# A change to a kernel

A Trainium2 kernel in raw Bass. Each change is traced through the code before it is run; then its result is given, and at the end why.

## The inputs

From the reference program:

~~~python
kernel_name = 'mk_macaron_d1_jaxref_r8_a09fb3'
_drawn_inputs = setup_inputs
def setup_inputs(seed: int=0):
    np.random.seed(seed)
    _w = jnp.asarray
    def _L0_attn_setup():
        import jax, jax.numpy as jnp
        import numpy as np
        HIDDEN = 256
        HEADS = 16
        HEAD_DIM = HIDDEN // HEADS
        NEG = -10000000000.0
        key = jax.random.key(seed)
        k1, k2, k3 = jax.random.split(key, 3)
        x = jax.random.normal(k1, (2, 256, HIDDEN), dtype=jnp.float32)
        w_qkv = jax.random.normal(k2, (HIDDEN, 3 * HIDDEN), dtype=jnp.float32) / np.sqrt(HIDDEN)
        w_out = jax.random.normal(k3, (HIDDEN, HIDDEN), dtype=jnp.float32) / np.sqrt(HIDDEN)
        return {'x': x, 'w_qkv': w_qkv, 'w_out': w_out}
    _L0_attn_in = _L0_attn_setup()
    def _L0_ffn_setup():
        import jax, jax.numpy as jnp
        import numpy as np
        B, S, H, E, I, TOPK = (1, 128, 256, 16, 128, 2)
        SCALE = 1.0
        key = jax.random.key(seed)
        k0, k1, k2, k3 = jax.random.split(key, 4)
        hidden_states = jax.random.normal(k0, (B, S, H), dtype=jnp.float32)
        gate_w = jax.random.normal(k1, (E, H), dtype=jnp.float32) * 0.02
        gate_up_proj = jax.random.normal(k2, (E, H, 2 * I), dtype=jnp.float32) / np.sqrt(H)
        down_proj = jax.random.normal(k3, (E, I, H), dtype=jnp.float32) / np.sqrt(I)
        return {'hidden_states': hidden_states, 'gate_w': gate_w, 'gate_up_proj': gate_up_proj, 'down_proj': down_proj}
    _L0_ffn_in = _L0_ffn_setup()
    _d = {'L0_attn_x': _L0_attn_in['x'], 'L0_attn_w_qkv': _L0_attn_in['w_qkv'], 'L0_attn_w_out': _L0_attn_in['w_out'], 'L0_ffn_gate_w': _L0_ffn_in['gate_w'], 'L0_ffn_gate_up_proj': _L0_ffn_in['gate_up_proj'], 'L0_ffn_down_proj': _L0_ffn_in['down_proj']}
    _x0 = _d['L0_attn_x']
    _d['L0_attn_x'] = jax.random.normal(jax.random.fold_in(jax.random.key(seed), 1), (16, 256, 256), dtype=_x0.dtype)
    del _x0
    return _d
def setup_inputs(seed=0):
    import zlib
    import numpy as np
    out = dict(_drawn_inputs(seed))
    spreads = {}
    factors = {}
    for name, (base, spread) in spreads.items():
        noise = np.random.default_rng([zlib.crc32(name.encode()), seed]).standard_normal(out[name].shape)
        drawn = base * np.exp(spread * noise) if base else spread * noise
        out[name] = jnp.asarray(drawn.astype(out[name].dtype))
    for name, factor in factors.items():
        out[name] = (out[name] * factor).astype(out[name].dtype)
    return out
~~~

## The kernel

This version passes the check below. Parts that the changes do not touch are left out, as marked.

~~~python
import concourse.bass as bass
from concourse import mybir
from contextlib import ExitStack
F32 = mybir.dt.float32
BF16 = mybir.dt.bfloat16
F16 = mybir.dt.float16
U32 = mybir.dt.uint32
I32 = mybir.dt.int32
ALU = mybir.AluOpType
ACT = mybir.ActivationFunctionType
AX = mybir.AxisListType
P = 128
def macaron_block(nc, x_in, w_qkv, w_out, gate_w, gate_up, down, out):
    B, S, H = x_in.shape
    NT = B * S // P
# ... lines 16 to 18 left out
    TOPK = 2
    EW = 32
    NE_T = B * S * TOPK // P + E
    RING = 4
# ... lines 23 to 25 left out
    CUT = (0, 16, 28, NT)
    CLASSES = len(CUT) - 1
    WIDE = [CUT[a + 1] - CUT[a] for a in range(CLASSES)]
    CLASS = [slice(CUT[a], CUT[a + 1]) for a in range(CLASSES)]
    SHARED_T = NE_T - E
    SURE_0 = (CUT[1] * P * TOPK - E * (P - 1)) // P
    SURE_1 = (CUT[2] * P * TOPK - E * (P - 1) - E * P) // P // RING * RING
    ORDER = list(range(SURE_1)) + list(range(SHARED_T, NE_T)) + list(range(SURE_1, SHARED_T))
    DONE_0 = CUT[1] * TOPK + E
    DONE_1 = CUT[2] * TOPK + E
# ... lines 36 to 48 left out
    HEADS, D = 16, H // 16
    NEG = -1e30
    SLOTS = 7
# ... lines 52 to 56 left out
    G = HEADS // 4
    COUNTED = CUT[1] // 2 + 4
# ... lines 59 to 64 left out
    with ctx:
# ... lines 66 to 110 left out
        top = [sb(f"top{k}", [P, NT]) for k in range(TOPK)]
# ... lines 112 to 115 left out
        wsum = sb("wsum", [P, NT])
        wrec = sb("wrec", [P, NT])
        weight = sb("weight", [P, NT, TOPK])
# ... lines 119 to 159 left out
        BUFS = 3
        ROWS = SLOTS * D
# ... lines 162 to 165 left out
        qT, kT = ([(shared[:, (2 * a + i) * half:(2 * a + i + 1) * half] if i < 2 else spare[:, a * half:(a + 1) * half])
                   .bitcast(BF16).rearrange("p (h n) -> p h n", h=HEADS) for i in range(BUFS)] for a in range(2))
        TWO_ONES = 1.0 + 127.0 / 2 ** 16
        kT_words = [(shared[:, (2 + i) * half:(3 + i) * half] if i < 2 else spare[:, half:2 * half])[ROWS // 32 * 32:P, :]
                    for i in range(BUFS)]
# ... lines 171 to 175 left out
        nmaxT = sb("nmaxT", [3 * HEADS, S], BF16)
# ... lines 177 to 208 left out
        row_places = [gathered_rows[:, t % RING, :, :] for t in range(CUT[1])]
# ... lines 210 to 217 left out
        class Table:
            pass
        table = []
        for a in range(CLASSES):
# ... lines 222 to 234 left out
            tb.counts = (region[9] if a == 0 else source_bank[:, n:2 * n]).rearrange("p (e t) -> p e t", e=E)
# ... lines 236 to 255 left out
        last_names = ("agg_ready", "root_step", "root_ready", "gate_done", "gated",
                      "logits_ready", "picks_ready", "counts_done", "counts_ready", "seg_step", "seg_ready", "slots_ready", "passed_ready",
                      "passed_transposed", "eid_ready", "row_ready", "ids_ready", "xe_transposed", "xeT_ready", "gu_done", "silu_ready",
                      "idx_ready", "hid_ready", "weights_ready", "down_done", "ye_ready", "x_done")
        at = {n: sem(f"{n}_at") for n in (
# ... lines 261 to 263 left out
            "nmax_ready", "nmax_transposed", "nmaxT_ready", "maxed", "scoreT_done", "exp_ready", "masked", "pv_done",
# ... lines 265 to 273 left out
        scattered = [sem(f"scattered{a}") for a in range(1, CLASSES)]
# ... lines 275 to 301 left out
        def chain(dve, ins):
            count[0] += 1
            n = count[0]
            ins.then_inc(step, 1)
            yield
            dve.wait_ge(step, n)
        def exists(j):
            return not isinstance(j, int) or 0 <= j < NE_T
        block = ctx.enter_context(nc.Block())
        FETCH, MIX, MOMENTS, ROOT, NORM, Q, K, V = "fetch", "mix", "moments", "root", "norm", "q", "k", "v"
        HI_Q, HI_K, LEFT_Q, LEFT_K = "hi q", "hi k", "left q", "left k"
        MID_Q, MID_K, LOW_Q, LOW_K = "mid q", "mid k", "low q", "low k"
        SCORE, MAX, T, MASK, PV, UN, TR, PR = "score", "max", "scoreT", "mask", "pv", "untranspose", "transpose", "project"
        STATS, AGG, ROOT_L, ROW_L, GATE, ODDS = "stats", "agg", "root l", "row l", "gate", "odds"
        COUNT, PASSED, CC, ROUTE, SCATTER = "count", "passed", "cc", "route", "scatter"
        PE_TURN = [(-1, SCORE, 3), (-2, PASSED, 0), (-2, T, 5), (-2, T, 6), (-1, SCORE, 4), (-2, PV, 0), (-1, SCORE, 5),
                   (-2, T, 7), (-2, T, 8), (-1, SCORE, 6), (-2, T, 9), (0, COUNT, 0), (-2, COUNT, 1), (-1, SCORE, 7), (-2, PV, 1),
                   (-2, T, 10), (-2, T, 11), (-1, SCORE, 8), (-1, SCORE, 9), (-2, PV, 2), (0, V, 0), (-2, PV, 3),
                   (-1, SCORE, 10), (1, NORM, 0), (-1, SCORE, 11), (-2, UN, 0), (-2, UN, 1), (1, Q, 0), (-1, MAX, 0), (-2, TR, 0), (1, K, 0),
# ... lines 321 to 328 stand in the diff
                    (19, LEFT_Q, 0), (16, PR, 0), (16, PR, 1), (18, SCORE, 0), (16, STATS, 0), (18, SCORE, 1), (16, AGG, 0), (18, SCORE, 2),
                    (16, ROUTE, 5), (18, SCORE, 3), (19, LEFT_K, 0), (16, ROUTE, 6), (18, SCORE, 4), (16, ROUTE, 7), (18, SCORE, 5), (19, LOW_Q, 0),
                    (18, SCORE, 6)]
        POOL_TURN = [(8, FETCH, 2), (3, MASK, 10), (3, MASK, 11), (8, FETCH, 3), (7, ROOT, 0), (9, FETCH, 0), (4, SCATTER, 0), (4, SCATTER, 1),
                     (4, SCATTER, 2), (4, SCATTER, 3), (4, SCATTER, 4), (4, SCATTER, 5), (4, SCATTER, 6), (4, MASK, 1), (4, MASK, 2),
                     (3, ROOT_L, 0), (4, SCATTER, 7), (4, MASK, 4), (4, MASK, 5), (9, FETCH, 1), (4, SCATTER, 8), (4, MASK, 7), (4, MASK, 8),
                     (4, SCATTER, 9)]
        SP_TURN = [(0, HI_Q, 0), (0, MID_Q, 0), (0, LOW_Q, 0), (0, HI_K, 0), (0, MID_K, 0), (0, LOW_K, 0), (-1, MAX, 0)]
        def batches(steps, part):
            for i in range(-max(o for o, _, _ in steps), B - min(o for o, _, _ in steps)):
                for o, kind, n in steps:
                    if 0 <= i + o < B:
                        part(kind, n, i + o)
        bankA, bankB, bankC = bank[5], bank[6], bank[7]
        OF = {Q: 0, HI_Q: 0, LEFT_Q: 0, MID_Q: 0, LOW_Q: 0, K: 1, HI_K: 1, LEFT_K: 1, MID_K: 1, LOW_K: 1}
        SLOT_OF = {HI_Q: (0, 3, 4), MID_Q: (1, 5), LOW_Q: (2, 6), HI_K: (0, 5, 6), MID_K: (1, 3), LOW_K: (2, 4)}
        def after(eng, s, n):
            if n > 0:
                eng.wait_ge(s, n)
        def score_of(n):
            return (0, 4 * n, 4) if n < G else (1, 2 * (n - G), 2)
        def scoreT_of(n):
            g, i = n // 3, n % 3
            return (0, 4 * g + 2 * i, 2) if i < 2 else (1, 4 * g, 4)
        def attn_gather(pool, b, n):
            t, j = b * 2 + n // TOPK, n % TOPK
            r = t % RING
            if j == 0:
                after(pool, at["mixed"], t - RING + 1)
            results = grouped[0:DONE * P, :] if t < EARLY else grouped
            nc.gpsimd.indirect_dma_start(got[r][j], None, results, bass.IndirectOffsetOnAxis(slot[:, t, j:j + 1], 0))\
                .then_inc(at[f"gathered{r}"], 16)
        def attn_root(pool, b):
            pool.wait_ge(at["var_ready"], b + 1)
            ts = slice(2 * b, 2 * b + 2)
            nc.gpsimd.tensor_tensor(rstd[:, ts], var[:, ts], minus_half[:, 0:2], ALU.pow).then_inc(at["rstd_ready"], 1)
# ... lines 365 to 372 stand in the diff
            nc.gpsimd.tensor_tensor(rstd[:, ts], var[:, ts], minus_half[:, 0:2], ALU.pow).then_inc(l["root_step"], 1)
            pool.wait_ge(l["root_step"], b + 1)
            nc.gpsimd.tensor_tensor(offset[:, ts], mean[:, ts], rstd[:, ts], ALU.mult).then_inc(l["root_ready"], 1)
        def write_ids(t):
            return nc.gpsimd.tensor_copy(row_places[t][:, :, H:H + 1].bitcast(U32), ids[:, t, :].unsqueeze(2)).then_inc(l["ids_ready"], 1)
        def ids_of(pool, t):
            pool.wait_ge(l["row_ready"], t + 1)
            write_ids(t)
        def scatter(t, k, signal):
            a = sum(t >= c for c in CUT[1:-1])
# ... lines 383 to 402 stand in the diff
            pool.wait_ge(l["seg_step"], a + 1)
            nc.gpsimd.memset(table[a].seg[:, :, 0:1], 0.0).then_inc(l["seg_ready"], 1)
        def attn_pool(pool):
            pool.wait_ge(first_block["ye_ready"], NE_T)
            segments(0)
            segment_starts(pool, 0)
            for cut, first_id, wide in zip(CUT, ID_0, WIDE):
                nc.gpsimd.iota(ids[:, cut:cut + wide, :], [[TOPK * P, wide], [1, TOPK]], base=first_id, channel_multiplier=TOPK).then_inc(const_step, 1)
            def part(kind, n, b):
                if kind == FETCH and b > 1:
                    if 2 * b == EARLY and n == 0:
                        for r in range(RING):
                            pool.wait_ge(ye_stored[r], stores(NE_T))
                    attn_gather(pool, b, n)
                if kind == ROOT and b > 0:
                    attn_root(pool, b)
                if kind == ROOT_L and b < B - 1:
                    root_l(pool, b)
                    if 2 * b + 2 == CUT[2]:
# ... lines 422 to 429 stand in the diff
                    pool.sem_inc(pool_turn, 1)
                    m = (pr1 if second else pr0)[g % 2][:, :, 0:P]
                    nc.gpsimd.affine_select(out=m, in_=m, compare_op=ALU.is_ge, fill=0.0, base=0,
                                            pattern=[[0, 4], [1, P]], channel_multiplier=-1).then_inc(at["masked"], 1)
            batches(POOL_TURN, part)
# ... lines 435 to 447 stand in the diff
                    i = {HI_Q: 0, HI_K: 0, MID_Q: 1, MID_K: 1, LOW_Q: 2, LOW_K: 2}[kind]
                    after(sp, at[ready[kind] if kind in ready else "low_ready"], 2 * b + x + 1)
                    after(sp, at["scoreT_done"], 3 * G * (b - BUFS + 1))
                    if b < BUFS:
                        after(sp, at["ones_set"], RING + 1)
                        for r in range(RING):
                            sp.wait_ge(ye_stored[r], stores(NE_T))
                    for slot_no in SLOT_OF[kind]:
                        dst = (qT, kT)[x][b % BUFS][slot_no:ROWS:SLOTS, :, :]
                        sp.dma_start(dst.rearrange("d (h e) n -> d h (e n)", e=2), parts[:, x, i, :])\
                            .then_inc(at[("stacked_q", "stacked_k")[x]], 16)
            batches(SP_TURN, part)
        def count_class(pe, a, dst):
# ... lines 461 to 468 left out
        def attn_tensor(pe):
# ... lines 470 to 473 left out
            def part(kind, n, b):
                if kind == NORM:
# ... lines 476 to 495 left out
                elif kind == COUNT:
                    if b == B - 1:
                        after(pe, at["v_ready"], B)
                        count_class(pe, 1, bank[6])
                elif kind == PASSED:
                    if b == B - 1:
                        after(pe, at["v_ready"], B)
# ... lines 503 to 515 left out
                elif kind == V:
# ... lines 517 to 522 left out
                elif kind == SCORE:
                    u, h0, nh = score_of(n)
                    if n == 0:
                        after(pe, at["stacked_q"], 16 * SLOTS * (b + 1))
                        after(pe, at["stacked_k"], 16 * SLOTS * (b + 1))
                        after(pe, at["nmaxT_ready"], b)
                    if n == 1:
                        pe.wait_ge(l["gated"], min(b + 2, B))
                    after(pe, at["max_ready"], 3 * G * b + n - 1)
                    dst, w = bank[3 + n % 2], P * (u + 1)
                    q, k = qT[b % BUFS], kT[b % BUFS]
                    for i in range(nh):
                        nc.tensor.matmul(dst[:, i * w:(i + 1) * w], q[0:ROWS, h0 + i, u * P:(u + 1) * P], k[0:ROWS, h0 + i, 0:w],
# ... lines 536 to 545 left out
                elif kind == T:
                    kt, h0, nh = scoreT_of(n)
                    if n == 0:
                        after(pe, at["maxed"], 16 * (b + 1))
# ... lines 550 to 553 left out
                    else:
                        after(pe, at["exp_ready"], 3 * G * b + n - 2)
                    dst, w = bank[n % 3], S - kt * P
                    q, k = qT[b % BUFS], kT[b % BUFS]
                    for i in range(nh):
                        h = h0 + i
                        last = nc.tensor.matmul(dst[:, i * w:(i + 1) * w], k[0:ROWS + 3, h, kt * P:(kt + 1) * P],
                                                q[0:ROWS + 3, h, kt * P:S], start=(i == 0), stop=(i == nh - 1),
                                                skip_group_check=True)
                    last.then_inc(at["scoreT_done"], 1)
                elif kind == PV:
                    after(pe, at["masked"], 2 * G * b + 2 * n + 2)
                    after(pe, at["oT_ready"], G * b + n)
# ... lines 567 to 577 left out
                elif kind == UN:
                    after(pe, at["oT_ready"], G * (b + 1))
                    after(pe, at["exp_ready"], 3 * G * b + 10 + n)
                    for g in range(G):
                        last = nc.tensor.transpose(bank[n][:, g * P:(g + 1) * P], oT[:, g, n * P:(n + 1) * P], ident[:, :])
                    last.then_inc(at["o_transposed"], 1)
                elif kind == TR:
                    after(pe, at["att_ready"], 2 * b + n + 1)
                    if n:
                        after(pe, at["exp_ready"], 3 * G * (b + 1))
# ... lines 588 to 597 left out
        def make_row(act):
# ... lines 599 to 601 left out
            if RING <= t < CUT[1]:
                act.wait_ge(at[f"gathered{t % RING}"], landed_rows(t - RING))
            elif t == 0:
                act.wait_ge(at["mixed"], NT)
            elif t == CUT[1]:
                act.wait_ge(at["stacked_q"], 16 * SLOTS * B)
                act.wait_ge(at["stacked_k"], 16 * SLOTS * B)
                act.wait_ge(at["low_ready"], 2 * B)
                act.wait_ge(at["qk_done"], 2 * B)
                act.wait_ge(at["scoreT_done"], 3 * G * (B - 2))
            elif t == CUT[1] + 7:
                act.wait_ge(at["pv_done"], G * B)
            elif t == CUT[1] + 11:
                act.wait_ge(at["o_transposed"], 2 * B)
            elif t >= CUT[2]:
# ... lines 617 to 624 stand in the diff
        def odds(act, b):
            act.wait_ge(l["root_step"], b + 1)
            for u in range(2):
                t = 2 * b + u
                last = nc.scalar.activation(prob[:, t, :], prob[:, t, :], ACT.Exp, scale=rstd[:, t:t + 1])
            last.then_inc(l["logits_ready"], 1)
        def middle_of(act, kind, b):
            x = OF[kind]
            after(act, at["left_ready"], 2 * b + x + 1)
            nc.scalar.copy(parts[:, x, 1, :], left[:, x, :]).then_inc(at["mid_ready"], 1)
        def attn_scalar(act):
            def part(kind, n, b):
                if kind == GATE:
                    if b == 0:
# ... lines 639 to 645 left out
                elif kind == ODDS:
                    if b < B - 1:
                        odds(act, b)
                elif kind == CC:
# ... lines 650 to 652 left out
                elif kind == ROW_L:
                    make_rows(act, n, b)
                elif kind == NORM:
# ... lines 656 to 663 left out
                elif kind in (MID_Q, MID_K):
                    if (kind, b) != (MID_Q, 0):
                        middle_of(act, kind, b)
                elif kind == V:
                    after(act, at["v_done"], b + 1)
                    after(act, at["pv_done"], G * (b - 1))
                    nc.scalar.copy(v_sb[b % 2][:, :, :, 0:D], bankB[:, :].rearrange("p (u h d) -> p u h d", u=2, d=D))\
                        .then_inc(at["v_ready"], 1)
                elif kind == PV:
                    after(act, at["pv_done"], G * b + n + 1)
                    nc.scalar.copy(oT[:, n, :], bankC[:, n % 2 * S:(n % 2 + 1) * S]).then_inc(at["oT_ready"], 1)
                elif kind == MAX:
                    after(act, at["nmax_transposed"], b + 1)
                    after(act, at["maxed"], 16 * b)
                    nc.scalar.copy(nmaxT[:, :], bank[3][:, :].bitcast(BF16)[0:3 * HEADS, 0:S]).then_inc(at["nmaxT_ready"], 1)
                elif kind == T:
                    kt, h0, nh = scoreT_of(n)
                    g = n // 3
                    after(act, at["scoreT_done"], 3 * G * b + n + 1)
                    if n % 3 == 0:
                        after(act, at["pv_done"], G * b + g - 1)
# ... lines 685 to 697 left out
        def route(dve, a):
            ts, wide, tb = CLASS[a], WIDE[a], table[a]
            dve.wait_ge(l["logits_ready"], CUT[a + 1] // 2)
            ranked = prob[:, ts, :]
            yield from chain(dve, nc.vector.tensor_scalar(ranked, ranked, 1.0, None, ALU.add))
            yield from chain(dve, nc.vector.reciprocal(ranked, ranked))
            for j in range(TOPK):
                yield from chain(dve, nc.vector.tensor_reduce(top[j][:, ts], ranked, AX.X, ALU.max))
                yield from chain(dve, nc.vector.tensor_tensor(tb.eq, ranked, over_e(top[j], ts), ALU.is_equal))
                yield from chain(dve, nc.vector.tensor_tensor(tb.cand, tb.eq, rev[:, :].unsqueeze(1).broadcast_to([P, wide, E]), ALU.mult))
                yield from chain(dve, nc.vector.tensor_reduce(first[:, ts], tb.cand, AX.X, ALU.max))
                yield from chain(dve, nc.vector.tensor_tensor(tb.pick[j], tb.cand, over_e(first, ts), ALU.is_equal))
                if j == 0:
                    yield from chain(dve, nc.vector.scalar_tensor_tensor(out=tb.rest, in0=tb.pick[0], scalar=-2.0, in1=prob[:, ts, :],
# ... lines 712 to 722 stand in the diff
            else:
                dve.wait_ge(l["counts_done"], a + 1)
            dve.wait_ge(l["seg_ready"], a + 1)
            yield from chain(dve, nc.vector.tensor_tensor_scan(flat(tb.cum), flat(tb.seg), flat(tb.counts), 0.0, ALU.mult, ALU.add))
            total = tb.cum[:, :, wide - 1]
            if a == 0:
                nc.vector.tensor_copy(upto[0], total)
                nc.vector.tensor_copy(tally[:, 0, :], total)
            elif a == 1:
                nc.vector.tensor_tensor(upto[1], total, upto[0], ALU.add)
                nc.vector.tensor_tensor(tally[:, 0, :], total, upto[0], ALU.add)
            else:
                nc.vector.scalar_tensor_tensor(out=tally[:, 0, :], in0=total, scalar=float(P - 1), in1=upto[1], op0=ALU.add, op1=ALU.add)
            yield from chain(dve, nc.vector.tensor_tensor(tb.slot_e, tb.cum, tb.counts, ALU.subtract))
# ... lines 737 to 793 left out
            nc.vector.tensor_scalar(slot[:, ts, :], slot_f[:, ts, :], -1.0, float(NE_T * P - 1), ALU.mult, ALU.add).then_inc(l["slots_ready"], 1)
            known = (1, 3, 4)[a] * E
            yield from chain(dve, nc.vector.tensor_scalar(past[0:SHARED_T, 0:known], flat(end)[0:SHARED_T, 0:known], place[0:SHARED_T, :],
                                                          None, ALU.is_le))
            if a > 0:
                dve.wait_ge(l["passed_transposed"], a)
            nc.vector.tensor_reduce(passed[0:SHARED_T, :], past[0:SHARED_T, 0:known], AX.X, ALU.add).then_inc(l["passed_ready"], 1)
            if a == 1:
                nc.vector.tensor_tensor(ahead_of, upto[1], threshold, ALU.subtract)
                nc.vector.tensor_tensor(spread, begin[:, 2, :], full[1], ALU.subtract)
                nc.vector.tensor_scalar(extra, full[0], 1.0, None, ALU.add)
                yield from chain(dve, nc.vector.tensor_tensor(start, full[1], ntile[:, 2, :], ALU.add))
                yield from chain(dve, nc.vector.tensor_tensor(start, start, extra, ALU.max))
                nc.vector.scalar_tensor_tensor(out=from_rest, in0=start, scalar=float(P), in1=threshold, op0=ALU.mult, op1=ALU.subtract)
# ... lines 808 to 813 stand in the diff
            dve.wait_ge(l["passed_transposed"], a + 1)
            if a == 0:
                nc.vector.tensor_scalar(eid[:, SURE_1:SURE_1 + E], rev[0:1, :], -1.0, float(E), ALU.mult, ALU.add)
# ... lines 817 to 822 stand in the diff
                attn_part(dve, kind, 0, b)
            routing = [route(dve, a) for a in range(2)]
            counted = [False]
            def advance(b, n):
                if not counted[0] or (b, n) >= (COUNTED - 2, 4):
# ... lines 828 to 851 stand in the diff
                half_mixed = []
                for u in range(2):
                    t = b * 2 + u
                    r = t % RING
                    after(dve, at[f"gathered{r}"], 16 * TOPK * (t // RING + 1))
                    half_mixed.append(mark(nc.vector.scalar_tensor_tensor(out=mix[:, u, :], in0=got[r][0][:, 0:H], scalar=weight[:, t, 0:1],
                                                                          in1=x_sb[:, t, :], op0=ALU.mult, op1=ALU.add)))
                for u in range(2):
                    t = b * 2 + u
                    dve.wait_ge(step, half_mixed[u])
                    nc.vector.scalar_tensor_tensor(out=x_sb[:, t, :], in0=got[t % RING][1][:, 0:H], scalar=weight[:, t, 1:2],
                                                   in1=mix[:, u, :], op0=ALU.mult, op1=ALU.add).then_inc(at["mixed"], 1)
            elif kind == MOMENTS:
# ... lines 865 to 873 left out
            elif kind == NORM:
# ... lines 875 to 890 left out
            elif kind == SCORE:
                u, h0, nh = score_of(n)
                after(dve, at["score_done"], 3 * G * b + n + 1)
                nc.vector.tensor_reduce(mx[:, u, h0:h0 + nh], bank[3 + n % 2][:, :].rearrange("p (h k) -> p h k", h=nh),
                                        AX.X, ALU.max).then_inc(at["max_ready"], 1)
            elif kind == MAX:
                after(dve, at["max_ready"], 3 * G * (b + 1))
# ... lines 898 to 904 left out
            elif kind == UN:
                after(dve, at["o_transposed"], 2 * b + n + 1)
                o = bank[n][:, :].rearrange("p (h d) -> p h d", d=VW)
                link(dve, nc.vector.reciprocal(rsum[:, n, :], o[:, :, D]))
# ... lines 909 to 954 left out
        def last_sync(sp):
            def load(j):
                p = j % PLACES_X
                if j == 0:
                    sp.wait_ge(at["scoreT_done"], 3 * G * B)
                    for r in range(RING):
                        sp.wait_ge(at[f"gathered{r}"], landed_rows(CUT[1] - RING + r))
                elif j == SURE_0:
                    sp.wait_ge(scattered[0], 16 * TOPK * WIDE[1])
                elif j == SURE_1:
                    sp.wait_ge(scattered[1], 16 * TOPK * WIDE[2])
# ... lines 966 to 972 left out
            def load_results(t):
                a = sum(t >= c for c in CUT[1:-1])
                if t == CUT[a]:
# ... lines 976 to 978 left out
                    store(t - LATE)
                first_row = ID_0[a] + (t - CUT[a]) * TOPK * P
                sp.dma_start(late[:, t % LATE, :, :], returned[first_row:first_row + TOPK * P, :].rearrange("(p k) h -> p k h", k=TOPK)).then_inc(late_loaded[t % LATE], 16)
            loaded = 0
            for j in range(NE_T):
                load(j)
                while loaded < NT and j >= BLEND_FROM + AHEAD - 1 and (loaded < LATE or j >= blended_by[loaded - LATE] + AHEAD):
                    load_results(loaded)
                    loaded += 1
            for t in range(loaded, NT):
                load_results(t)
            for t in range(NT - LATE, NT):
                store(t)
# ... lines 992 to 1015 stand in the diff
                into = returned if j < DONE_0 else returned[0:ID_0[0], :] if j < DONE_1 else returned[0:ID_0[1], :]
                nc.gpsimd.indirect_dma_start(into, bass.IndirectOffsetOnAxis(idx[:, j:j + 1], 0), yl[j % PLACES_Y], None)\
                    .then_inc(yl_returned[j % PLACES_Y], 16)
# ... lines 1019 to 1025 stand in the diff
            if j in (0, SURE_0, SURE_1 + E):
                eng.wait_ge(l["eid_ready"], (0, SURE_0, SURE_1 + E).index(j) + 1)
        def last_tensor(pe):
            expert = [pe.alloc_register(f"expert{r}_l") for r in range(RING)]
            def read_expert(j):
                wait_for_expert(pe, j)
                pe.reg_load(expert[j % RING], eid[0:1, j:j + 1])
            def transpose_in(j):
                u = j % 2
                p, loads = j % PLACES_X, j // PLACES_X + 1
                if j < 2:
                    pe.wait_ge(at["x_done"], 2 * B - 1 + j)
                pe.wait_ge(xl_loaded[p], 16 * loads)
                for c in range(HC):
# ... lines 1040 to 1060 left out
            for j in range(NE_T + 1):
# ... lines 1062 to 1069 left out
                else:
                    count_class(pe, 2, bank[4])
                    pe.wait_ge(at["left_ready"], 2 * B)
# ... lines 1073 to 1075 left out
        def last_scalar(act):
            expert = [act.alloc_register(f"weight{r}_l") for r in range(2)]
# ... lines 1078 to 1091 left out
                read_expert(j)
                weights_in(j)
            read_expert(2)
            odds(act, B - 1)
            nc.scalar.preload_act_table(ACT.Silu)
            evac_in(0)
            for j in range(NE_T):
                u = j % 2
                if j > 0 and rows_made[0] < NT:
                    make_row(act)
                if j + 1 < NE_T:
                    evac_in(j + 1)
                act.wait_ge(l["gu_done"], j + 1)
                nc.scalar.activation(silu[:, u, :], bank[2 + u][:, 0:I], ACT.Silu).then_inc(l["silu_ready"], 1)
# ... lines 1106 to 1112 stand in the diff
                    dve.wait_ge(l["silu_ready"], j + 1)
                    nc.vector.tensor_tensor(hid[:, u, :], bank[2 + u][:, I:2 * I], silu[:, u, :], ALU.mult).then_inc(l["hid_ready"], 1)
                    nc.vector.tensor_copy(idx[:, j:j + 1], xl[j % PLACES_X][:, H:H + 1].bitcast(U32)).then_inc(l["idx_ready"], 1)
                if j > 0:
                    p = (j - 1) % PLACES_Y
                    dve.wait_ge(l["down_done"], j)
                    if j > PLACES_Y:
                        dve.wait_ge(yl_returned[p], returns(p, j - 1))
                    nc.vector.tensor_copy(yl[p], bank[6 + (j - 1) % 2][:, 0:H]).then_inc(l["ye_ready"], 1)
            def combine(t):
                r = t % LATE
                stored_first = stores(NE_T) if r < RING else kept(r - RING, len(range(r - RING, ROUNDS, BACK)))
                dve.wait_ge(late_loaded[r], stored_first + 16 * (t // LATE + 1))
                link(dve, nc.vector.scalar_tensor_tensor(out=mix[:, t % 2, :], in0=late[:, t % LATE, 0, :], scalar=weight[:, t, 0:1],
                                                         in1=x_sb[:, t, :], op0=ALU.mult, op1=ALU.add))
                nc.vector.scalar_tensor_tensor(out=x_sb[:, t, :], in0=late[:, t % LATE, 1, :], scalar=weight[:, t, 1:2],
                                               in1=mix[:, t % 2, :], op0=ALU.mult, op1=ALU.add).then_inc(l["x_done"], 1)
            tiles, since = 0, 0
            for reached in route(dve, 2):
                if reached == "counts" or tiles and since == 5:
                    expert_tile(tiles)
# ... lines 1134 to 1139 stand in the diff
                expert_tile(j)
                if j == EXPERTS_AT:
                    experts_of(dve, 2)
                if j in blended_by:
                    combine(combined)
                    combined += 1
            for t in range(combined, NT):
                combine(t)
        @block.sync
        def _(sp):
            step_ = NT // LOADS
            sp.dma_start(x_sb[:, 0:RING, :], x_tiles[:, 0:RING, :]).then_inc(x_begun, 16)
            sp.dma_start(x_sb[:, RING:step_, :], x_tiles[:, RING:step_, :]).then_inc(x_loaded[0], 16)
            for c in range(1, LOADS):
# ... lines 1154 to 1192 left out
        def _(pool):
# ... lines 1194 to 1362 left out
        def _(pe):
# ... lines 1364 to 1375 left out
        def first_scalar(act):
# ... lines 1377 to 1418 left out
            expert = [act.alloc_register(f"weight{r}_f") for r in range(2)]
# ... lines 1420 to 1468 left out
        def _(act):
# ... lines 1470 to 1491 left out
        def first_vector(dve):
# ... lines 1493 to 1544 left out
            def choose(h):
# ... lines 1546 to 1548 left out
                for j in range(TOPK):
                    link(dve, nc.vector.tensor_reduce(top[j][:, ts], src[:, ts, :], AX.X, ALU.max))
                    link(dve, nc.vector.tensor_tensor(eq[:, ts, :], src[:, ts, :], over_e(top[j], ts), ALU.is_equal))
# ... lines 1552 to 1562 left out
                link(dve, nc.vector.tensor_tensor(wsum[:, ts], top[0][:, ts], top[1][:, ts], ALU.add))
                link(dve, nc.vector.reciprocal(wrec[:, ts], wsum[:, ts]))
                for j in range(TOPK):
                    nc.vector.scalar_tensor_tensor(out=weight[:, ts, j], in0=top[j][:, ts], scalar=0.5, in1=wrec[:, ts],
# ... lines 1567 to 1693 left out
            attn_part(dve, NORM, 0, 0)
            expert_round(NK - 1, range(RING, RING + 1))
        @block.vector
        def _(dve):
            dve.wait_ge(gw_loaded, 16)
            link(dve, nc.vector.tensor_reduce(gw_mean, gw_sb, AX.X, ALU.add))
            link(dve, nc.vector.tensor_scalar(gw_mean, gw_mean, -1.0 / H, None, ALU.mult))
            nc.vector.tensor_scalar(gw_centred, gw_sb, gw_mean, -1.0, ALU.add, ALU.mult).then_inc(gw_ready, 1)
            dve.wait_ge(gate_made, 1)
            dve.wait_ge(consts, CONSTS)
            nc.vector.memset(gwT[:, :, E:EW], 0.0)
            nc.vector.memset(eid[:, NE_T:NE_T + 4], 0)
            nc.vector.tensor_copy(lane_h[:, :], lane[:, :]).then_inc(halves_ready, 1)
            nc.vector.tensor_copy(tile_h[:, :], tile_no[:, :]).then_inc(halves_ready, 1)
            nc.vector.tensor_copy(token_h[:, :, :], token[:, :].unsqueeze(2).broadcast_to([P, NT, TOPK])).then_inc(halves_ready, 1)
            nc.vector.tensor_copy(gwT_centred, bank[7][:, HC * E:2 * HC * E].rearrange("p (c e) -> p c e", e=E))
# ... lines 1710 to 1717 stand in the diff
    import concourse.bacc as _bacc
    from concourse.bass_utils import run_bass_kernel_spmd as _run
    nc = _bacc.Bacc("TRN2", target_bir_lowering=False, num_devices=1)
    arrays, args = {}, []
    for name in _INS:
        a = _np.ascontiguousarray(inputs[name])
        arrays[f"in_{name}_dram"] = a
        args.append(nc.dram_tensor(f"in_{name}_dram", a.shape, mybir.dt.from_np(a.dtype), kind="ExternalInput").ap())
    shape = arrays["in_L0_attn_x_dram"].shape
    args.append(nc.dram_tensor("out_0_dram", shape, F32, kind="ExternalOutput").ap())
    macaron_block(nc, *args)
    r = _run(nc, [arrays], core_ids=[0])
    return r.results[0]["out_0_dram"]
~~~

## The check

Each version is built for the chip and then run in the instruction-level simulator with its race detector on. The run must end, and the outputs must be finite and agree with the reference within bounds. A version can fail by a data race, a semaphore race, a deadlock, NaN or inf, wrong values, a read of memory that it has not written, or a refusal by the build. The simulator fills memory that was never written with NaN and refuses most reads of bytes that still belong to an earlier tile.

## Change 1, to the kernel above

~~~diff
--- before.py
+++ after.py
@@ -321,8 +321,8 @@
                    (1, GATE, 0), (-2, TR, 1), (-2, PR, 0), (-2, PR, 1), (0, SCORE, 0), (-1, T, 0), (0, SCORE, 1), (-1, T, 1),
                    (-1, T, 2), (-1, T, 3), (0, SCORE, 2), (-1, T, 4)]
         ACT_TURN = [(12, MID_Q, 0), (12, HI_K, 0), (10, T, 0), (10, T, 1), (10, T, 2), (10, T, 3), (10, ROW_L, 1), (10, T, 4),
-                    (10, T, 5), (10, T, 6), (10, PV, 0), (10, T, 7), (10, T, 8), (10, ROW_L, 2), (10, PV, 1), (10, T, 9),
-                    (9, ODDS, 0), (10, T, 10), (12, CC, 0), (10, T, 11), (10, PV, 2), (12, MID_K, 0), (10, PV, 3), (12, V, 0), (13, NORM, 0),
+                    (10, T, 5), (10, T, 6), (10, PV, 0), (9, ODDS, 0), (10, T, 7), (10, T, 8), (10, ROW_L, 2), (10, PV, 1), (10, T, 9),
+                    (10, T, 10), (12, CC, 0), (10, T, 11), (10, PV, 2), (12, MID_K, 0), (10, PV, 3), (12, V, 0), (13, NORM, 0),
                     (10, ROW_L, 3), (11, MAX, 0), (13, HI_Q, 0), (10, TR, 0), (10, TR, 1), (13, GATE, 0), (10, ROW_L, 4)]
         DVE_TURN = [(16, ROUTE, 0), (17, SCORE, 7), (20, MIX, 0), (17, SCORE, 8), (16, ROUTE, 1), (17, SCORE, 9), (18, LOW_K, 0), (20, MOMENTS, 0),
                     (16, ROUTE, 2), (17, SCORE, 10), (16, ROUTE, 3), (17, SCORE, 11), (16, UN, 0), (17, MAX, 0), (16, UN, 1), (16, ROUTE, 4), (20, NORM, 0),
@@ -365,8 +365,8 @@
             pool.wait_ge(at["rstd_ready"], b + 1)
             nc.gpsimd.tensor_tensor(mean[:, ts], var[:, ts], rstd[:, ts], ALU.mult).then_inc(at["deviation_ready"], 1)
         l = last_block
-        SCATTER_FROM = 13
-        scattered_first = [0]
+        SCATTER_FROM, PLACED_AT = 12, 9
+        scattered_rows = [0]
         def root_l(pool, b):
             ts = slice(2 * b, 2 * b + 2)
             pool.wait_ge(l["agg_ready"], b + 1)
@@ -383,20 +383,19 @@
             target = grouped[0:(NE_T - (0, SURE_0, SURE_1)[a]) * P, :]
             nc.gpsimd.indirect_dma_start(target, bass.IndirectOffsetOnAxis(slot[:, t, k:k + 1], 0), row_places[t][:, k, :], None)\
                 .then_inc(signal, 16)
-        def scatter_first(pool):
-            t, k = scattered_first[0] // TOPK, scattered_first[0] % TOPK
-            if t >= CUT[1]:
-                return
-            scattered_first[0] += 1
+        def scatter_next(pool):
+            t, k = scattered_rows[0] // TOPK, scattered_rows[0] % TOPK
+            scattered_rows[0] += 1
             if t == 0 and k == 0:
                 pool.wait_ge(const_step, 7 + CLASSES)
                 ids_of(pool, 0)
-                pool.wait_ge(l["slots_ready"], 1)
             if k == 0:
+                if t in CUT:
+                    pool.wait_ge(l["slots_ready"], CUT.index(t) + 1)
                 pool.wait_ge(l["ids_ready"], t + 1)
-            elif t + 1 < CUT[1]:
+            elif t + 1 < NT:
                 ids_of(pool, t + 1)
-            scatter(t, k, at[f"gathered{t % RING}"])
+            scatter(t, k, at[f"gathered{t % RING}"] if t < CUT[1] else scattered[0 if t < CUT[2] else 1])
         def segments(a):
             nc.gpsimd.memset(table[a].seg, 1.0).then_inc(l["seg_step"], 1)
         def segment_starts(pool, a):
@@ -422,8 +421,8 @@
                         pool.wait_ge(at["scoreT_done"], 3 * G * (B - 2))
                         segments(1)
                         segment_starts(pool, 1)
-                if kind == SCATTER and b >= SCATTER_FROM:
-                    scatter_first(pool)
+                if kind == SCATTER and b >= SCATTER_FROM and not (b == B - 1 and n < PLACED_AT and scattered_rows[0] >= TOPK * CUT[1]):
+                    scatter_next(pool)
                 if kind == MASK:
                     g, second = n // 3, n % 3 == 2
                     after(pool, at["exp_ready"], 3 * G * b + n + 1)
@@ -435,13 +434,13 @@
         def attn_sync(sp):
             def part(kind, n, b):
                 if kind == MAX:
+                    after(sp, at["nmaxT_ready"], b + 1)
+                    after(sp, at["scoreT_done"], 3 * G * (b - BUFS + 1))
+                    sp.dma_start(qT[b % BUFS][ROWS:ROWS + 3, :, :], nmaxT[:, :]).then_inc(at["maxed"], 16)
                     if b == B - 2:
                         sp.wait_ge(l["slots_ready"], 1)
                         for g in range(0, E, 4):
                             sp.dma_start(wd_sb[:, g:g + 4, :], down[g:g + 4].rearrange("e i h -> i e h")).then_inc(wd_loaded, 16)
-                    after(sp, at["nmaxT_ready"], b + 1)
-                    after(sp, at["scoreT_done"], 3 * G * (b - BUFS + 1))
-                    sp.dma_start(qT[b % BUFS][ROWS:ROWS + 3, :, :], nmaxT[:, :]).then_inc(at["maxed"], 16)
                 else:
                     x = OF[kind]
                     ready = {HI_Q: "hi_ready", HI_K: "hi_ready", MID_Q: "mid_ready", MID_K: "mid_ready"}
@@ -617,8 +616,10 @@
                 act.wait_ge(at[f"gathered{t % RING}"], landed_rows(CUT[1] - RING + t % RING))
             nc.scalar.activation(row_places[t][:, :, 0:H], x_sb[:, t, :].unsqueeze(1).broadcast_to([P, TOPK, H]), ACT.Identity,
                                  scale=rstd[:, t:t + 1], bias=offset[:, t:t + 1]).then_inc(l["row_ready"], 1)
-        ROWS_AT = {(SCATTER_FROM - 1, 1): 1, (SCATTER_FROM - 1, 2): 1, (SCATTER_FROM - 1, 3): 1, (SCATTER_FROM - 1, 4): 1, (SCATTER_FROM, 1): 1, (SCATTER_FROM, 2): 1, (SCATTER_FROM, 3): 2, (SCATTER_FROM, 4): 1,
-                   (SCATTER_FROM + 1, 1): 1, (SCATTER_FROM + 1, 2): 1, (SCATTER_FROM + 1, 3): 2, (SCATTER_FROM + 1, 4): 1, (SCATTER_FROM + 2, 1): 1, (SCATTER_FROM + 2, 2): 1, (SCATTER_FROM + 2, 3): 4, (SCATTER_FROM + 2, 4): 3}
+        ROWS_AT = {(SCATTER_FROM - 1, 1): 1, (SCATTER_FROM - 1, 2): 1, (SCATTER_FROM - 1, 3): 1, (SCATTER_FROM - 1, 4): 1,
+                   (SCATTER_FROM, 1): 1, (SCATTER_FROM, 2): 1, (SCATTER_FROM, 3): 2, (SCATTER_FROM, 4): 1,
+                   (SCATTER_FROM + 1, 1): 1, (SCATTER_FROM + 1, 2): 1, (SCATTER_FROM + 1, 3): 2, (SCATTER_FROM + 1, 4): 1,
+                   (B - 2, 1): 1, (B - 2, 2): 1, (B - 2, 3): 1, (B - 2, 4): 1, (B - 1, 1): 1, (B - 1, 2): 1, (B - 1, 3): 2, (B - 1, 4): 1}
         def make_rows(act, n, b):
             for _ in range(ROWS_AT.get((b, n), 0)):
                 make_row(act)
@@ -712,11 +713,6 @@
                                                                          op0=ALU.mult, op1=ALU.add))
                     ranked = tb.rest
             nc.vector.tensor_tensor(picks[:, ts, :], tb.pick[0], tb.pick[1], ALU.add).then_inc(l["picks_ready"], 1)
-            yield from chain(dve, nc.vector.tensor_tensor(wsum[:, ts], top[0][:, ts], top[1][:, ts], ALU.add))
-            yield from chain(dve, nc.vector.reciprocal(wrec[:, ts], wsum[:, ts]))
-            for j in range(TOPK):
-                nc.vector.scalar_tensor_tensor(out=weight[:, ts, j], in0=top[j][:, ts], scalar=0.5, in1=wrec[:, ts],
-                                               op0=ALU.mult, op1=ALU.mult)
             yield "counts"
             if a == 0:
                 dve.wait_ge(l["counts_ready"], 1)
@@ -808,6 +804,12 @@
                 yield from chain(dve, nc.vector.tensor_tensor(from_mixed, spread, full[0], ALU.add))
                 nc.vector.scalar_tensor_tensor(out=from_mixed, in0=from_mixed, scalar=float(P), in1=mixed_at, op0=ALU.mult, op1=ALU.subtract)
                 yield from chain(dve, nc.vector.tensor_tensor(spread, spread, start, ALU.add))
+            yield "placed"
+            yield from chain(dve, nc.vector.tensor_tensor(wsum[:, ts], top[0][:, ts], top[1][:, ts], ALU.add))
+            yield from chain(dve, nc.vector.reciprocal(wrec[:, ts], wsum[:, ts]))
+            for j in range(TOPK):
+                nc.vector.scalar_tensor_tensor(out=weight[:, ts, j], in0=top[j][:, ts], scalar=0.5, in1=wrec[:, ts],
+                                               op0=ALU.mult, op1=ALU.mult)
         def experts_of(dve, a):
             tiles = (slice(0, SURE_0), slice(SURE_0, SURE_1), slice(SURE_1, SHARED_T))[a]
             places = (slice(0, SURE_0), slice(SURE_0, SURE_1), slice(SURE_1 + E, NE_T))[a]
@@ -817,6 +819,10 @@
             link(dve, nc.vector.tensor_copy(eid_all[:, tiles], passed_l[a][:, tiles]))
             nc.vector.tensor_scalar(eid[:, places], eid_all[:, tiles], E - 1, None, ALU.bitwise_and).then_inc(l["eid_ready"], 1)
         ROUTE_FROM, BEFORE_LAST = (CUT[1] // 2, 5), 23
+        STEPS_AT = {(CUT[1] // 2, 5): 2, (CUT[1] // 2, 7): 2, (CUT[1] // 2 + 1, 7): 2}
+        STEPS_AT.update({(CUT[1] // 2 + 2, n): 2 for n in (5, 7)})
+        STEPS_AT.update({(CUT[1] // 2 + 3, n): 2 for n in (1, 3)})
+        COUNTS_1 = {4: 3, 5: 3, 6: 4, 7: 4}
         def attn_vector(dve):
             begun = ((LEFT_Q, 0), (LOW_Q, 0), (MIX, 1), (LEFT_K, 0), (LOW_K, 0), (MOMENTS, 1), (NORM, 1))
             for kind, b in begun:
@@ -828,24 +834,26 @@
                     counted[0] = next(routing[0], None) == "counts" or counted[0]
             def part(kind, n, b):
                 if kind == ROUTE:
-                    if ROUTE_FROM <= (b, n) and b < B - 1:
-                        for _ in range(1 + n % 2):
+                    if b == B - 2 and n in COUNTS_1:
+                        for _ in range(COUNTS_1[n]):
+                            next(routing[1])
+                    elif ROUTE_FROM <= (b, n) and b < B - 1:
+                        for _ in range(STEPS_AT.get((b, n), 1)):
                             advance(b, n)
                     elif b == B - 1 and n == 0:
                         for _ in routing[0]:
                             pass
-                        for reached in routing[1]:
-                            if reached == "counts":
-                                break
                         for _ in range(BEFORE_LAST):
                             next(routing[1])
                     elif b == B - 1 and n == 4:
-                        for _ in routing[1]:
-                            pass
+                        for reached in routing[1]:
+                            if reached == "placed":
+                                break
                         experts_of(dve, 0)
                 elif not ((kind, b) in begun or b == 0 and kind in (MIX, MOMENTS, NORM)):
                     attn_part(dve, kind, n, b)
             batches(DVE_TURN, part)
+            return routing[1]
         stats_by = {}
         def attn_part(dve, kind, n, b):
             if kind == MIX:
@@ -992,24 +1000,15 @@
             sp.wait_ge(stored, 16 * NT)
         BEFORE_ROOT = 2
         def last_pool(pool):
-            for _ in range(scattered_first[0], TOPK * CUT[1]):
-                scatter_first(pool)
+            def scatter_up_to(t):
+                for _ in range(scattered_rows[0], TOPK * t):
+                    scatter_next(pool)
             pool.wait_ge(at["scoreT_done"], 3 * G * B)
             segments(2)
             segment_starts(pool, 2)
-            def scatter_rows(t0, t1):
-                for t in range(t0, t1):
-                    pool.wait_ge(l["ids_ready"], t + 1)
-                    for k in range(TOPK):
-                        if k and t + 1 < NT:
-                            ids_of(pool, t + 1)
-                        scatter(t, k, scattered[0 if t < CUT[2] else 1])
-            ids_of(pool, CUT[1])
-            pool.wait_ge(l["slots_ready"], 2)
-            scatter_rows(CUT[1], CUT[1] + BEFORE_ROOT)
+            scatter_up_to(max(CUT[1], scattered_rows[0] // TOPK + BEFORE_ROOT))
             root_l(pool, B - 1)
-            scatter_rows(CUT[1] + BEFORE_ROOT, CUT[2])
-            pool.wait_ge(l["slots_ready"], 3)
+            scatter_up_to(CUT[2])
             between = 2
             def give_back(j):
                 pool.wait_ge(l["ye_ready"], j + 1)
@@ -1019,7 +1018,7 @@
             for t in range(CUT[2], NT):
                 for j in range((t - CUT[2]) * between, (t - CUT[2] + 1) * between):
                     give_back(j)
-                scatter_rows(t, t + 1)
+                scatter_up_to(t + 1)
             for j in range(WIDE[2] * between, NE_T):
                 give_back(j)
         def wait_for_expert(eng, j):
@@ -1106,7 +1105,7 @@
                 if j + 2 < NE_T:
                     weights_in(j + 2)
                     read_expert(j + 3)
-        def last_vector(dve):
+        def last_vector(dve, weights_left):
             def expert_tile(j):
                 u = j % 2
                 if j < NE_T:
@@ -1134,6 +1133,8 @@
                     tiles, since = tiles + 1, 0
                 since += 1
             experts_of(dve, 1)
+            for _ in weights_left:
+                pass
             assert tiles < PASSED_AT and tiles + 2 < SURE_0
             combined = 0
             for j in range(tiles, NE_T + 1):
@@ -1710,8 +1711,7 @@
             nc.vector.tensor_copy(gwT[:, :, 0:E], bank[7][:, 0:HC * E].rearrange("p (c e) -> p c e", e=E)).then_inc(gate_ready, 1)
             dve.wait_ge(consts, CONSTS)
             first_vector(dve)
-            attn_vector(dve)
-            last_vector(dve)
+            last_vector(dve, attn_vector(dve))
 _INS = ["L0_attn_x", "L0_attn_w_qkv", "L0_attn_w_out", "L0_ffn_gate_w", "L0_ffn_gate_up_proj", "L0_ffn_down_proj"]
 def kernel(**inputs):
     import numpy as _np
~~~

### Trace

1. The hunks, in order.
 - ACT_TURN: `(9, ODDS, 0)` moves from after `T,9` to after `PV,0`.
 - Pool: `SCATTER_FROM` 13 becomes 12. `scatter_first` becomes `scatter_next`, which waits on `slots_ready` per class and picks `gathered{r}` or `scattered[a]`.
 - Pool part: scatters of class 1 may start in batch 15 at n=9.
 - SP: the `maxed` DMA moves ahead of the `wd_sb` loads.
 - `ROWS_AT`: rows now start at (11, 1), then (12,·), (13,·), (14,·), (15,·). This touches `row_places`, `row_ready` and the waits in `make_row`.
 - `route`: the `wsum`/`wrec`/`weight` block moves to after a new `yield "placed"`.
 - `STEPS_AT` and `COUNTS_1`: new step counts, with routing[1] begun in batch 14.
 - `last_pool` uses `scatter_up_to`. `last_vector` receives and drains `weights_left`.

2. Constants: B=16, P=128, NT=32, E=16, TOPK=2, NE_T=80, CUT=(0,16,28,32), G=4, so T has 12 parts per batch. SURE_0=16, COUNTED=12.

3. Does routing[1] stop exactly at "counts" after batch 14? The yields are add 1 and reciprocal (2), then five for j=0 plus `rest` (8), five for j=1 (13), and `picks` with "counts" (14). `COUNTS_1` gives 3+3+4+4=14, so the 23 steps at (15, 0) begin after "counts", as before. routing[0] makes 2+1+2 in batch 8, then seven ones and a two in batch 9: 14 as well. It then holds until (10, 4). Both counts agree.

4. Are weights still made before use? routing[0] is exhausted by (15, 0). routing[1] breaks at "placed" and is drained by `for _ in weights_left` before any `combine`. route(dve, 2) is exhausted by its own loop. The slices `top[j][:, ts]`, `wsum[:, ts]` and `weight[:, ts, j]` are disjoint by class, and the attention MIX reads of `weight` are earlier on DVE. This closes.

5. Scatter count: ten per batch in 12, 13 and 14 make 30. Two more in batch 15 finish t=15, n=2..8 are skipped, and n=9 issues t=16, k=0 after `slots_ready` ≥ 2. `scatter_up_to` continues from `scattered_rows`, so none is lost. Whether class 0's slots come within the 16 steps between (10, 4) and (11, 7) depends on lines 737 to 793, which are left out.

6. SP: the wd wait now comes after MAX 14's DMA, so T of batch 14 no longer waits behind SP's `slots_ready` wait. ODDS b=13 in ACT batch 14 waits `root_step` ≥ 14. Pool issues that root after MASK 1 and 2 of batch 14, which need only exp 0 to 2. The scatters in front use rows 10 to 13 and wait `row_ready` of rows that earlier batches or this batch's ROW_L 1 make. No cycle appears here.

7. Row timing. `ROWS_AT` has `(SCATTER_FROM - 1, 1): 1`, so ACT makes row 0 at b=11, n=1. Before the change this was b=12. In ACT_TURN, `(10, ROW_L, 1)` stands after `(10, T, 3)` and before `(10, T, 4)`. `make_row` for t=0 executes `act.wait_ge(at["mixed"], NT)`, that is mixed ≥ 32. Question: can 32 be reached while ACT stands between T 3 and T 4 of batch 11?

8. `mixed` rises by 1 for each of two tiles per MIX, so 32 needs MIX of b=15. DVE_TURN begins `(16, ROUTE, 0), (17, SCORE, 7), (20, MIX, 0)`. MIX b=15 runs at i=-5, where SCORE 7 is b=12. The vector queue is strict FIFO, as the Trainium skill's TensorE page states for VectorE, so MIX 15 stands behind DVE's SCORE 7 of batch 12. That part waits `score_done` ≥ 3*4*12+7+1 = 152.

9. PE at i=13 has SCORE of b=12 (offset -1) and T of b=11 (offset -2). Its order is SCORE 3, PASSED, T 5, T 6, SCORE 4, PV 0, SCORE 5, T 7, T 8, SCORE 6, T 9, COUNT, COUNT, SCORE 7. SCORE 7 of 12 therefore stands behind T 7 of 11.

10. T 7 of batch 11 writes bank[7 % 3] and takes `after(pe, at["exp_ready"], 3 * G * b + n - 2)`, which is 132+5 = 137. Lines 550 to 553 are left out, but they stand between the n==0 branch and this `else`. T 7 reuses T 4's bank, so the printed wait is the natural one for it. ACT has made exps T 0 to T 3 of batch 11, so `exp_ready` = 136. The 137th is ACT's T 4, behind ROW_L 1.

11. Could earlier PE parts be the real limit? T 6 needs 136, which is met. PV 0 needs `masked` ≥ 90, from MASK 1 and 2, which need exp 134 and 135, also met. PE therefore gets as far as T 7 and stops. The cycle is:
 - ACT row 0 waits for DVE MIX 15.
 - MIX 15 waits behind SCORE 7 of 12.
 - PE SCORE 7 of 12 waits behind T 7 of 11.
 - T 7 of 11 waits for ACT T 4 of 11, which is behind row 0.

12. Check against the earlier schedule: row 0 at (12, 1) followed T 3 of batch 12. PE issues T 0 of batch 12 after SCORE 7 of batch 12, so MIX 15 was already reachable. The old placement closes and the one-batch move does not. MIX's position in DVE_TURN is not altered by any hunk.

13. Remaining places: rows 16 and 17 are now made at (14, 3) and (14, 4). Row 16 waits `stacked_q` and `stacked_k` = 16*7*16, `low_ready` 32, `qk_done` 32 and `scoreT_done` 168. SP issues all of batch 15's stacks ahead of MAX 14, which T 0 of 14 needs, so these waits are reachable. Row 23's `pv_done` wait is not met in the turn, since `ROWS_AT` totals 23 rows.

14. Weighing: the route counts, deferred weights and scatter counts hold. The row 0 wait forms a closed cycle on every schedule and is met in attention batch 11, before the new scatters at batch 12. One unseen part is the branch of T's wait in lines 550 to 553. The forecast is a hang.

Verdict before the run: it deadlocks (chance of passing: 7 in 100).

### Result

The version deadlocked.

~~~text
DeadlockException: Deadlock detected!
simulate(): machine quiescent with 48 timeline(s) still parked — deadlock:
  core 0 I-13132: parked on SemWait { wait: SyncWait { sync_type: semaphore, id: 140, ant_name: Some("score_done_at"), wait_mode: sem_ge_imm, wait_value: Some(151), wait_reg: None }, receive_overhead_ns: 7 }
  core 0 I-2033: parked on SemWait { wait: SyncWait { sync_type: semaphore, id: 147, ant_name: Some("exp_ready_at"), wait_mode: sem_ge_imm, wait_value: Some(137), wait_reg: None }, receive_overhead_ns: 8 }
  core 0 I-5996: parked on SemWait { wait: SyncWait { sync_type: semaphore, id: 147, ant_name: Some("exp_ready_at"), wait_mode: sem_ge_imm, wait_value: Some(137), wait_reg: None }, receive_overhead_ns: 29 }
[cut]
~~~

## Trying a fix

Step 11 found this cycle. The two `exp_ready` 137 waits fit PE's T 7 and Pool's MASK 4 of batch 11. `score_done` 151 = 144+6+1 is DVE's SCORE 6 of batch 12, one part before step 8's SCORE 7. The message is cut.

~~~diff
--- before.py
+++ after.py
@@ -617,5 +617,5 @@
             nc.scalar.activation(row_places[t][:, :, 0:H], x_sb[:, t, :].unsqueeze(1).broadcast_to([P, TOPK, H]), ACT.Identity,
                                  scale=rstd[:, t:t + 1], bias=offset[:, t:t + 1]).then_inc(l["row_ready"], 1)
-        ROWS_AT = {(SCATTER_FROM - 1, 1): 1, (SCATTER_FROM - 1, 2): 1, (SCATTER_FROM - 1, 3): 1, (SCATTER_FROM - 1, 4): 1,
+        ROWS_AT = {(SCATTER_FROM - 1, 2): 1, (SCATTER_FROM - 1, 3): 2, (SCATTER_FROM - 1, 4): 1,
                    (SCATTER_FROM, 1): 1, (SCATTER_FROM, 2): 1, (SCATTER_FROM, 3): 2, (SCATTER_FROM, 4): 1,
                    (SCATTER_FROM + 1, 1): 1, (SCATTER_FROM + 1, 2): 1, (SCATTER_FROM + 1, 3): 2, (SCATTER_FROM + 1, 4): 1,
~~~

Row 0 now follows exps 0 to 8 of batch 11, so PE can pass T 7, T 8, T 9 and SCORE 7 of batch 12, and DVE can reach MIX 15. Batch 11 still makes four rows, so every later row and scatter count stays. The remaining risk is `slots_ready`: class 0 has only 16 route steps before Pool needs it, and class 1 must be placed within `BEFORE_LAST` steps. Lines left out decide both. Chance of passing: 72 in 100.

The patched version passed the check.

The pass confirms that row 0 at (11, 2) breaks the cycle; no chip ran the patched version. It cures the fault and keeps the start of the rows in batch 11: row 0 moves from ROW_L 1 to ROW_L 2, and row 1 from ROW_L 2 to ROW_L 3. The `slots_ready` risk was a guess at left-out lines. "Placed within `BEFORE_LAST` steps" means class 1's `slots_ready`, not the later yield "placed".

## Why change 1 failed

A wait on an in-order queue must be reachable without any part queued behind it. Row 0's `act.wait_ge(at["mixed"], NT)` is such a wait. With `SCATTER_FROM` 13, row 0 followed T 3 of batch 12, and PE issues T 0 of 12 after SCORE 7 of 12; that protected the line.

The rule comes from the code's waits, with in-order queues from the Trainium skill's TensorE page. A chip would hang on these waits too (not run).

The trace in hindsight. Steps 7 to 11 decided it and reached the real cause.

Step 6 is imprecise in a side remark: rows 10 to 13 come from "earlier batches or this batch's ROW_L 1". Batch 11 makes four rows and batches 12 and 13 five each, so rows 9 to 13 are all batch 13's, and ROW_L 1 of 14 makes row 14.

Step 10 rested on left-out lines for T 7's branch; the parked 137 supports its reading. Step 5's doubt over class 0's slots is not met before this hang; the patched version keeps that route schedule and ends.

To carry over. When a shared constant moves work to an earlier batch, take each wait that moves with it, one-time waits of the first item included (here `mixed` for all tiles), and check that everything it needs can finish without any part queued behind it on the same engine.
